# A change to a kernel

A Trainium2 kernel in raw Bass. Each change is traced through the code before it is run; then its result is given, and at the end why.

## The inputs

The reference program's inputs, by name, type and shape:

~~~text
L0_attn_x: float32 [8, 1024, 256]
L0_attn_W_attn: float32 [768, 256]
L0_attn_b_attn: float32 [768]
L0_attn_W_proj: float32 [256, 256]
L0_attn_b_proj: float32 [256]
L0_attn_rel_emb: float32 [32, 16]
L0_ffn_in_proj_w: float32 [768, 256]
L0_ffn_in_proj_b: float32 [768]
L0_ffn_out_proj_w: float32 [256, 256]
L0_ffn_out_proj_b: float32 [256]
L0_ffn_ln1_g: float32 [256]
L0_ffn_ln1_b: float32 [256]
L0_ffn_ln2_g: float32 [256]
L0_ffn_ln2_b: float32 [256]
L0_ffn_wg: float32 [256, 8]
L0_ffn_w1: float32 [8, 256, 1024]
L0_ffn_b1: float32 [8, 1024]
L0_ffn_w2: float32 [8, 1024, 256]
L0_ffn_b2: float32 [8, 256]
~~~

## The kernel

This version passes the check below. Parts that the changes do not touch are left out, as marked.

~~~python
from contextlib import ExitStack
import numpy as np
import concourse.bass as bass
from concourse import mybir
F32 = mybir.dt.float32
BF16 = mybir.dt.bfloat16
I32 = mybir.dt.int32
U32 = mybir.dt.uint32
ALU = mybir.AluOpType
ACT = mybir.ActivationFunctionType
AX = mybir.AxisListType
P = 128
B, T, C = 8, 1024, 256
S = B * T
KB = C // P
TILES = S // P
GT = 4
GW = GT * P
NG = TILES // GT
EPS = 1e-5
FH = 4
FD = C // FH
NE = 8
# ... lines 24 to 27 left out
HG = 4
# ... lines 29 to 39 left out
class Core:
# ... lines 41 to 44 left out
    def keep(self, name, shape, dt=F32):
        return self.ctx.enter_context(self.nc.sbuf_tensor(name, shape, dt))
class Phase(ExitStack):
    def __init__(self, core, name):
        super().__init__()
        self.core, self.name, self.sems = core, name, []
    def sb(self, name, shape, dt=F32):
        return self.enter_context(self.core.nc.sbuf_tensor(f"{self.name}_{name}", shape, dt))
    def sem(self, name):
        sem = self.enter_context(self.core.nc.semaphore(f"{self.name}_{name}"))
        self.sems.append(sem)
        return sem
# ... lines 57 to 59 left out
    def _clear(self):
        for sem in self.sems:
            self.core.nc.gpsimd.sem_clear(sem)
        self.core.nc.all_engine_barrier()
def wait_apart(eng, sem, value):
    eng.wait_ge(sem, value)
    if not isinstance(value, int):
        eng.nop(nofuse=True)
def row_bcast(ap_1d, n):
    return bass.AP(tensor=ap_1d.tensor, offset=ap_1d.offset, ap=[[0, P], [1, n]])
# ... lines 70 to 77 left out
def under(g, k):
    return isinstance(g, int) and g < k
def over(ap, count, at):
    return ap.unsqueeze(at).to_broadcast(list(ap.shape[:at]) + [count] + list(ap.shape[at:]))
def prepare_constants(core, d, relrow, neard, neardT):
    nc = core.nc
    core.ident = core.keep("ident", [P, P])
    core.identb = core.keep("identb", [P, P], BF16)
    core.mask = core.keep("mask", [P, 4 * P], BF16)
    core.before = core.keep("before", [P, P])
    core.ones = core.keep("ones", [P, P])
    core.winT = core.keep("winT", [P, KB, 3 * C])
    core.woutT = core.keep("woutT", [P, KB, C])
    core.wattnT = core.keep("wattnT", [P, KB, 3 * C])
    core.wprojT = core.keep("wprojT", [P, KB, C])
    core.wg = core.keep("wg", [P, KB, NE])
    core.rows = {k: core.keep("row_" + k, [P, C]) for k in
                 ("ffn_v", "ffn_out", "ln1_g", "ln1_b", "ln2_g", "ln2_b", "attn_v", "proj")}
# ... lines 96 to 101 stand in the diff
        wraw = ph.sb("wraw", [P, 16, C])
        hankel = ph.sb("hankel", [P, 2 * AH, 2 * P])
        toeplitz = ph.sb("toeplitz", [P, 2 * AH, 2 * P])
        flip = ph.sb("flip", [P, P])
        embT = ph.sb("embT", [AH, NBUCKET])
# ... lines 107 to 112 left out
        s_w, s_emb, s_rows, s_line, s_near, s_neard, s_flip = (
            ph.sem(x) for x in ("w", "emb", "rows", "line", "near", "neard", "flip"))
        s_pool, s_dve, s_ident, s_tps, s_tsb, s_linesb = (
            ph.sem(x) for x in ("pool", "dve", "ident", "tps", "tsb", "linesb"))
# ... lines 117 to 119 left out
        for m in range(2):
            jobs.append((6 + m, core.woutT, m * P))
# ... lines 122 to 127 left out
        def _(sp):
            for k, (name, at, n) in enumerate((("L0_ffn_in_proj_w", 0, 6), ("L0_ffn_out_proj_w", 6, 2),
                                               ("L0_attn_W_attn", 8, 6), ("L0_attn_W_proj", 14, 2))):
                sp.dma_start(wraw[:, at:at + n, :], d[name].rearrange("(m p) c -> p m c", p=P)).then_inc(s_w, 16)
            sp.dma_start(core.wg[:, :, :], d["L0_ffn_wg"].rearrange("(k p) e -> p k e", p=P)).then_inc(s_rows, 16)
            for dst, src, n in (("ffn_v", d["L0_ffn_in_proj_b"][2 * C:3 * C], C), ("ffn_out", d["L0_ffn_out_proj_b"], C),
                                ("ln1_g", d["L0_ffn_ln1_g"], C), ("ln1_b", d["L0_ffn_ln1_b"], C),
                                ("ln2_g", d["L0_ffn_ln2_g"], C), ("ln2_b", d["L0_ffn_ln2_b"], C),
                                ("attn_v", d["L0_attn_b_attn"][2 * C:3 * C], C), ("proj", d["L0_attn_b_proj"], C)):
                sp.dma_start(core.rows[dst][:, :], row_bcast(src, n)).then_inc(s_rows, 16)
# ... lines 138 to 144 left out
            for way in range(2):
                for h in range(AH):
                    src = bass.AP(tensor=relrow.tensor, offset=(h * 2 + way) * 3 * P, ap=[[1, P], [1, 2 * P]])
# ... lines 148 to 157 left out
        def _(pool):
            nc.gpsimd.memset(core.ident[:, :], 0.0).then_inc(s_pool, 1)
            nc.gpsimd.memset(core.ones[:, :], 1.0).then_inc(s_pool, 1)
# ... lines 161 to 172 left out
        def _(dve):
            n = [0]
            def link(ins):
                n[0] += 1
                ins.then_inc(s_dve, 1)
# ... lines 178 to 231 left out
def prepare_experts(core, d, w12d, b12d):
    nc = core.nc
    FB = FF // P
    with Phase(core, "experts") as ph:
        w12 = ph.sb("w12", [P, KB, NE * C])
        b12 = ph.sb("b12", [P, NE * C])
        s_kept = ph.sem("kept")
# ... lines 239 to 244 left out
        s_w = [ph.sem("w0"), ph.sem("w1")]
        s_b2, s_b1, s_tps, s_tsb, s_w12ps, s_w12sb, s_b1w, s_b12ps, s_b12sb = (
            ph.sem(x) for x in ("b2", "b1", "tps", "tsb", "w12ps", "w12sb", "b1w", "b12ps", "b12sb"))
# ... lines 248 to 268 left out
        def _(pe):
            def body(e, u):
                half = e // 2 if isinstance(e, int) else None
                pe.wait_ge(s_w[u], (e - u) * 16 + 32)
                for q in range(4):
                    if not under(e, 1):
                        pe.wait_ge(s_tsb, e * 4 - 3 + q)
                    for fb in range(2 * q, 2 * q + 2):
                        for k in range(KB):
                            at = (fb % 2 * KB + k) * P
                            mm = nc.tensor.transpose(core.ps[:, q, at:at + P], w1[:, u, k, fb * P:(fb + 1) * P],
                                                     core.ident[:, :])
# ... lines 281 to 297 left out
        def copy_w1T(eng, copy, e, q):
# ... lines 299 to 301 left out
            copy(w1T[:, 2 * q:2 * q + 2, :], core.ps[:, q, :].rearrange("p (f c) -> p f c", f=2)).then_inc(s_tsb, 1)
        @block.scalar
        def _(act):
            def body(e, u):
                act.wait_ge(s_w12ps, e + 1)
                nc.scalar.copy(w12[:, :, bass.ds(e * C, C)],
# ... lines 308 to 310 left out
        def _(dve):
            dve.wait_ge(s_b1, 16 * NE)
            dve.wait_ge(s_b2, 16)
            def body(e, u):
                if not under(e, 1):
                    dve.wait_ge(s_b12ps, e)
                nc.vector.tensor_copy(b1w[:, :, :], b1T[:, bass.ds(e, 1), :].rearrange("p o f -> p (o f)")
                                      .unsqueeze(2).to_broadcast([P, FB, P])).then_inc(s_b1w, 1)
                for q in range(4):
                    copy_w1T(dve, nc.vector.tensor_copy, e, q)
                dve.wait_ge(s_b12ps, e + 1)
# ... lines 322 to 328 stand in the diff
    with Phase(core, name) as ph:
        xin = ph.sb("xin", [P, 2, GT, C])
        xres = ph.sb("xres", [P, 2, GT, C])
        xT = ph.sb("xT", [P, 2, KB, GW])
        qT = ph.sb("qT", [P, 2, 2, GW])
        kT = ph.sb("kT", [P, 2, FH, GW])
        vv = ph.sb("vv", [P, 2, GT, C])
        prob = ph.sb("prob", [P, 2, FH, P])
        probT = ph.sb("probT", [P, FH * P])
# ... lines 338 to 344 stand in the diff
        xst, xmv, xve, xrs = ph.sb("xst", [P, GT, 6]), ph.sb("xmv", [P, GT, 2]), ph.sb("xve", [P, GT]), ph.sb("xrs", [P, GT])
        yst, ymv, yve, yrs = ph.sb("yst", [P, GT, 6]), ph.sb("ymv", [P, GT, 2]), ph.sb("yve", [P, GT]), ph.sb("yrs", [P, GT])
        s_load = [ph.sem("load0"), ph.sem("load1")]
# ... lines 348 to 359 stand in the diff
        @block.sync
        def _(sp):
            def store(n, u):
                sp.wait_ge(s_y1, n + 1)
                sp.dma_start(y1g[:, bass.ds(n * GT * C, GT * C)], y1[:, u, :, :].rearrange(
                    "p t c -> p (t c)")).then_inc(s_store[u], 16)
            def body(n, u):
                if not under(n, 2):
                    sp.wait_ge(s_xres, n - 1)
                    sp.wait_ge(s_xTps, 2 * n - 2)
                sp.dma_start(xin[:, u, :, :].rearrange("p t c -> p (t c)"),
                             xg[:, bass.ds(n * GT * C, GT * C)]).then_inc(s_load[u], 16)
                if not under(n, 3):
                    store(n - 3, 1 - u)
            groups(sp, NG, 4, 0, body)
            for n in range(NG - 3, NG):
                store(n, n % 2)
            for u in range(2):
# ... lines 378 to 400 stand in the diff
                elif j == 2:
                    pe.wait_ge(s_qsb, 2 * n + 2)
                else:
                    pe.wait_ge(s_ksb, 2 * n + 1)
                for k in range(KB):
                    mm = nc.tensor.matmul(bank[QK], core.winT[:, k, j * P:(j + 1) * P], xT[:, u, k, :],
                                          start=(k == 0), stop=(k == KB - 1))
                mm.then_inc(s_qkps, 1)
            def project_v(n, u, h):
                if h == 0:
                    if not under(n, 2):
                        pe.wait_ge(s_res, 2 * (n - 1))
                    elif n == 1:
# ... lines 414 to 419 left out
                for t in (2 * h, 2 * h + 1):
                    for k in range(KB):
                        mm = nc.tensor.matmul(bank[VY][:, (t % 2) * C:(t % 2 + 1) * C], xT[:, u, k, t * P:(t + 1) * P],
                                              core.winT[:, k, 2 * C:3 * C], start=(k == 0), stop=(k == KB - 1))
                mm.then_inc(s_vps, 1)
            def scores(n, u, t):
                if t == 0:
# ... lines 427 to 435 stand in the diff
                                          skip_group_check=True)
                mm.then_inc(s_sps, 1)
            def transpose_p(n, t):
                pe.wait_ge(s_pn, 4 * n + t + 1)
                if not (under(n, 1) and t < 1):
                    pe.wait_ge(s_pTsb, 4 * n + t)
                for h in range(FH):
                    mm = nc.tensor.transpose(bank[PT][:, h * P:(h + 1) * P], prob[:, t % 2, h, :], core.ident[:, :])
                mm.then_inc(s_pTps, 1)
            def weigh_v(n, u, t):
# ... lines 446 to 449 left out
                for h in range(FH):
                    a = h % 2 * FD
                    mm = nc.tensor.matmul(bank[OO][a:a + FD, (h // 2) * P:(h // 2 + 1) * P],
# ... lines 453 to 455 left out
            def project_out(n, h, last):
# ... lines 457 to 459 left out
                elif h == 0:
                    pe.wait_ge(s_res, 2 * n)
                else:
                    pe.wait_ge(s_res, 2 * n + 1)
                for t in (2 * h, 2 * h + 1):
                    for k in range(KB):
# ... lines 466 to 495 stand in the diff
            project_v(0, 0, 1)
            pe.wait_ge(s_kz, 1)
            def body(n, u):
                prev, nxt, nxt2 = exist(n)
                scores(n, u, 0)
# ... lines 501 to 506 stand in the diff
                if nxt:
                    project_qk(n + 1, 1 - u, 1)
# ... lines 509 to 514 stand in the diff
                scores(n, u, 3)
                transpose_p(n, 2)
                if nxt:
                    project_qk(n + 1, 1 - u, 3)
                weigh_v(n, u, 2)
# ... lines 520 to 539 stand in the diff
                act.wait_ge(s_negm, 4 * n + t + 1)
                for h in range(FH):
                    ins = nc.scalar.activation(prob[:, t % 2, h, :], bank[SC[t % 2]][:, h * P:(h + 1) * P], ACT.Exp,
# ... lines 543 to 556 stand in the diff
                    r = slice(a * FD, (a + 1) * FD)
                    ins = nc.scalar.activation(kT[r, u, 2 * (j - 2) + a, :], bank[QK][r, :], ACT.Identity,
                                               bias=core.ffn_qk_b[r, j:j + 1], scale=1.0)
                ins.then_inc(s_ksb, 1)
            def o_out(n, t):
# ... lines 562 to 567 stand in the diff
            k_out(0, 0, 2)
            k_out(0, 0, 3)
            def body(n, u):
# ... lines 571 to 592 stand in the diff
                dve.wait_ge(s_load[u], (n - u) * 8 + 16)
                for t in range(GT):
                    ins = nc.vector.bn_stats(xst[:, t, :], xin[:, u, t, :])
                ins.then_inc(s_xst, 1)
                wait_apart(dve, s_xst, n + 1)
                for t in range(GT):
                    ins = nc.vector.bn_aggr(xmv[:, t, :], xst[:, t, :])
                ins.then_inc(s_xmv, 1)
                dve.wait_ge(s_xmv, n + 1)
                nc.vector.tensor_scalar(xve[:, :], xmv[:, :, 1], EPS, None, ALU.add).then_inc(s_xve, 1)
            def x_norm(n, u):
                dve.wait_ge(s_xrs, n + 1)
                for t in range(GT):
                    ins = nc.vector.tensor_scalar(xin[:, u, t, :], xin[:, u, t, :], xmv[:, t, 0:1], xrs[:, t:t + 1],
                                                  ALU.subtract, ALU.mult)
                ins.then_inc(s_xn, 1)
            def y_stats(n):
                dve.wait_ge(s_res, 2 * n + 2)
                for t in range(GT):
                    ins = nc.vector.bn_stats(yst[:, t, :], res[:, t, :])
                ins.then_inc(s_yst, 1)
                wait_apart(dve, s_yst, n + 1)
                for t in range(GT):
                    ins = nc.vector.bn_aggr(ymv[:, t, :], yst[:, t, :])
                ins.then_inc(s_ymv, 1)
                dve.wait_ge(s_ymv, n + 1)
                nc.vector.tensor_scalar(yve[:, :], ymv[:, :, 1], EPS, None, ALU.add).then_inc(s_yve, 1)
            def y_norm(n, u):
# ... lines 621 to 627 stand in the diff
                ins.then_inc(s_yn, 1)
            def maxima(n, t):
                dve.wait_ge(s_sps, 4 * n + t + 1)
                nc.vector.tensor_reduce(negm[:, t % 2, :], bank[SC[t % 2]].rearrange("p (h c) -> p h c", h=FH),
                                        AX.X, ALU.max, negate=True).then_inc(s_negm, 1)
            def normalise(n, t):
# ... lines 634 to 641 stand in the diff
            def q_out(n, u, j):
                dve.wait_ge(s_qkps, 4 * n + j + 1)
                nc.vector.tensor_scalar(qT[:, u, j, :], bank[QK], core.ffn_qk_b[:, j:j + 1], FD ** -0.5,
                                        ALU.add, ALU.mult).then_inc(s_qsb, 1)
            def v_out(n, u, h):
                dve.wait_ge(s_vps, 2 * n + h + 1)
                nc.vector.tensor_tensor(vv[:, u, 2 * h:2 * h + 2, :], bank[VY].rearrange("p (t c) -> p t c", t=2),
                                        over(core.rows["ffn_v"][:, :], 2, 1), ALU.add).then_inc(s_vsb, 1)
            def y_out(n, u, h):
                dve.wait_ge(s_yps, 2 * n + h + 1)
                dve.wait_ge(s_xres, n + 1)
# ... lines 653 to 662 stand in the diff
            q_out(0, 0, 0)
            q_out(0, 0, 1)
            v_out(0, 0, 0)
            v_out(0, 0, 1)
            def body(n, u):
                prev, nxt, nxt2 = exist(n)
# ... lines 669 to 671 left out
                if prev:
                    y_out(n - 1, 1 - u, 1)
# ... lines 674 to 677 left out
                if prev:
                    y_stats(n - 1)
                if nxt:
                    q_out(n + 1, 1 - u, 1)
                maxima(n, 2)
                pT_out(n, 1)
# ... lines 684 to 689 stand in the diff
                if nxt2:
                    x_stats(n + 2, u)
                if nxt:
                    v_out(n + 1, 1 - u, 0)
                pT_out(n, 3)
# ... lines 695 to 702 stand in the diff
            y_out(NG - 1, (NG - 1) % 2, 1)
            y_stats(NG - 1)
            y_norm(NG - 1, (NG - 1) % 2)
            logits_out(NG - 1)
        @block.gpsimd
        def _(pool):
            def x_rstd(n):
                pool.wait_ge(s_xve, n + 1)
# ... lines 711 to 716 stand in the diff
                nc.gpsimd.tensor_tensor(y1[:, u, :, :], y1[:, u, :, :], over(core.rows["ln1_g"][:, :], GT, 1),
                                        ALU.mult).then_inc(s_ymul, 1)
            def y_shift(n, u):
                pool.wait_ge(s_ymul, n + 1)
                nc.gpsimd.tensor_tensor(y1[:, u, :, :], y1[:, u, :, :], over(core.rows["ln1_b"][:, :], GT, 1),
                                        ALU.add).then_inc(s_y1, 1)
            def x_bias(n, u):
# ... lines 724 to 726 left out
                nc.gpsimd.tensor_tensor(xres[:, u, :, :], xin[:, u, :, :], over(core.rows["ffn_out"][:, :], GT, 1),
                                        ALU.add).then_inc(s_xres, 1)
# ... lines 729 to 731 left out
            def body(n, u):
                prev, nxt, nxt2 = exist(n)
                if prev:
# ... lines 735 to 737 left out
                if nxt2:
# ... lines 739 to 745 left out
def route_dispatch(core, name, logits, y1d, x, disp, sent):
    nc = core.nc
    RING = 8
    AT = 2 * C
    srcs = [a.rearrange("(p t) c -> p t c", p=P) for a in (y1d, x)]
    with Phase(core, name) as ph:
        def tile(n, *shape, dt=F32):
            return ph.sb(n, [P, *shape], dt)
        mx, se, first, keep, loc, rank, drop, dscan, t2, t3 = (tile(n, TILES) for n in (
            "mx", "se", "first", "keep", "loc", "rank", "drop", "dscan", "t2", "t3"))
# ... lines 756 to 763 left out
        s_dve, s_iota, s_dif, s_ex, s_rt, s_base, s_drt, s_dbase = (ph.sem(x) for x in (
# ... lines 765 to 767 left out
        gate, number = tile("gate", TILES), tile("number", TILES, dt=I32)
        s_load = [ph.sem(f"load{i}") for i in range(RING)]
        s_sent = core.indirect[0:RING]
        s_number, s_pad, s_cols = ph.sem("number"), ph.sem("pad"), ph.sem("cols")
        bank = [core.ps[:, i, :] for i in range(8)]
# ... lines 773 to 782 left out
        def _(pool):
# ... lines 784 to 787 left out
            for n in range(NG):
                pool.wait_ge(s_cols, n + 1)
# ... lines 790 to 800 left out
        def _(pe):
            pe.wait_ge(s_rt, 1)
            nc.tensor.matmul(bank[0][:, 0:NE], core.before[:, :], rowtot[:, 0:NE], start=True, stop=True)
            nc.tensor.matmul(bank[1][:, 0:NE], core.ones[:, :], rowtot[:, 0:NE], start=True, stop=True).then_inc(s_base, 1)
# ... lines 805 to 807 left out
        def _(dve):
            n = [0]
            def link(ins):
                n[0] += 1
                ins.then_inc(s_dve, 1)
                dve.wait_ge(s_dve, n[0])
            V = nc.vector
            link(V.tensor_reduce(mx[:, :], logits[:, :, :], AX.X, ALU.max))
            V.tensor_tensor(dif[:, :, :], logits[:, :, :], over(mx[:, :], NE, 2), ALU.subtract).then_inc(s_dif, 1)
# ... lines 817 to 867 left out
            for n in range(NG):
                q, rows = n % RING, slice(n * GT, (n + 1) * GT)
# ... lines 870 to 873 left out
                V.tensor_copy(ring[:, q, :, AT + 1].bitcast(I32), number[:, rows]).then_inc(s_cols, 1)
def experts(core, name, disp, w12d, b12d, out, base):
    nc = core.nc
    RING = 8
    AT = 2 * C
    rows = disp.rearrange("(g p t) c -> g p (t c)", p=P, t=GT)
    with Phase(core, name) as ph:
        w12 = ph.sb("w12", [P, KB, NE * C])
        b12 = ph.sb("b12", [P, NE * C])
        s_w = ph.sem("w")
        xs = ph.sb("xs", [P, RING, GT, AT + 8])
        xT = ph.sb("xT", [P, 2, KB, GW])
# ... lines 886 to 889 left out
        s_load = [ph.sem(f"load{r}") for r in range(RING)]
        s_sent = core.indirect[8:8 + RING]
        s_tps, s_tsb, s_zps, s_sum, s_st, s_mv, s_ve, s_sd, s_inv, s_rs, s_norm, s_scaled, s_fin = (ph.sem(x) for x in (
            "tps", "tsb", "zps", "sum", "st", "mv", "ve", "sd", "inv", "rs", "norm", "scaled", "fin"))
        bank = [core.ps[:, i, :] for i in range(8)]
        block = ph.block()
        @block.sync
        def _(sp):
            for n in range(NG):
# ... lines 899 to 901 left out
                sp.dma_start(xs[:, r, :, :].rearrange("p t c -> p (t c)"), rows[n, :, :]).then_inc(s_load[r], 16)
# ... lines 903 to 938 left out
        def _(act):
            def xT_out(n):
                for k in range(KB):
# ... lines 942 to 944 left out
                    nc.scalar.copy(xT[:, n % 2, k, :], bank[2 * (n % 2) + k]).then_inc(s_tsb, 1)
# ... lines 946 to 948 left out
            def normalise(n):
                r = n % RING
                act.wait_ge(s_rs, n + 1)
                for t in range(GT):
                    ins = nc.scalar.activation(res[:, r, t, :], res[:, r, t, :], ACT.Identity,
                                               bias=nb[:, n % 2, t:t + 1], scale=rs[:, n % 2, t:t + 1])
                ins.then_inc(s_norm, 1)
# ... lines 956 to 964 left out
        def _(dve):
            def sums(n):
                r = n % RING
                dve.wait_ge(s_load[r], 16 * (n // RING + 1))
                for h in range(2):
                    dve.wait_ge(s_zps, 2 * n + h + 1)
                    for t in (2 * h, 2 * h + 1):
                        ins = nc.vector.scalar_tensor_tensor(
                            out=res[:, r, t, :], in0=bank[4 + 2 * (n % 2) + h][:, (t % 2) * C:(t % 2 + 1) * C],
                            scalar=xs[:, r, t, AT:AT + 1], in1=xs[:, r, t, 0:C], op0=ALU.mult, op1=ALU.add)
                    ins.then_inc(s_sum, 1)
                dve.wait_ge(s_sum, 2 * n + 2)
                for t in range(GT):
                    ins = nc.vector.bn_stats(st[:, t, :], res[:, r, t, :])
                ins.then_inc(s_st, 1)
                dve.wait_ge(s_st, n + 1)
                for t in range(GT):
                    ins = nc.vector.bn_aggr(mv[:, n % 2, t, :], st[:, t, :])
                ins.then_inc(s_mv, 1)
                dve.wait_ge(s_mv, n + 1)
                nc.vector.tensor_scalar(ve[:, n % 2, :], mv[:, n % 2, :, 1], EPS, None, ALU.add).then_inc(s_ve, 1)
            def factors(n):
# ... lines 987 to 991 left out
                nc.vector.scalar_tensor_tensor(out=nb[:, n % 2, :], in0=mv[:, n % 2, :, 0], scalar=-1.0,
                                               in1=rs[:, n % 2, :], op0=ALU.mult, op1=ALU.mult).then_inc(s_rs, 1)
            def scale(n):
                r = n % RING
                dve.wait_ge(s_norm, n + 1)
                nc.vector.tensor_tensor(res[:, r, :, :], res[:, r, :, :], over(core.rows["ln2_g"][:, :], GT, 1),
                                        ALU.mult).then_inc(s_scaled, 1)
                dve.wait_ge(s_scaled, n + 1)
                nc.vector.tensor_tensor(res[:, r, :, :], res[:, r, :, :], xs[:, r, :, C:2 * C], ALU.add).then_inc(s_fin, 1)
# ... lines 1001 to 1019 left out
def attention_qkv(core, x, qd, kd, vall):
    nc = core.nc
    rows = x.rearrange("(g t p) c -> g p t c", p=P, t=GT)
    with Phase(core, "qkv") as ph:
        xin = ph.sb("xin", [P, 2, GT, C])
        xT = ph.sb("xT", [P, 2, KB, GW])
# ... lines 1026 to 1028 left out
        s_load = [ph.sem("load0"), ph.sem("load1")]
        s_store = [ph.sem(f"store{j}") for j in range(4)]
        (s_xst, s_xmv, s_xve, s_xrs, s_xn, s_tps, s_tsb0, s_tsb1, s_qkps, s_f, s_hi, s_r, s_mid, s_lo, s_vps, s_vsb) = (
            ph.sem(x) for x in ("xst", "xmv", "xve", "xrs", "xn", "tps", "tsb0", "tsb1", "qkps", "f", "hi", "r",
                                "mid", "lo", "vps", "vsb"))
        bank = [core.ps[:, i, :] for i in range(8)]
        QK, V = (2, 3, 6, 7), (4, 5)
# ... lines 1036 to 1093 left out
        def _(act):
            def xT_out(n, u):
                act.wait_ge(s_tps, 2 * n + 1)
                nc.scalar.copy(xT[:, u, 0, :], bank[0]).then_inc(s_tsb0, 1)
            def high(n, j):
# ... lines 1099 to 1101 left out
                nc.scalar.copy(part[:, j, 0, :], f[:, j, :]).then_inc(s_hi, 1)
            def middle(n, j):
                act.wait_ge(s_r, 4 * n + j + 1)
                nc.scalar.copy(part[:, j, 1, :], f[:, j, :]).then_inc(s_mid, 1)
# ... lines 1106 to 1119 left out
        def _(dve):
            def x_stats(n, u):
                dve.wait_ge(s_load[u], (n - u) * 8 + 16)
                for t in range(GT):
                    ins = nc.vector.bn_stats(xst[:, t, :], xin[:, u, t, :])
                ins.then_inc(s_xst, 1)
                wait_apart(dve, s_xst, n + 1)
                for t in range(GT):
                    ins = nc.vector.bn_aggr(xmv[:, t, :], xst[:, t, :])
                ins.then_inc(s_xmv, 1)
                dve.wait_ge(s_xmv, n + 1)
                nc.vector.tensor_scalar(xve[:, :], xmv[:, :, 1], EPS, None, ALU.add).then_inc(s_xve, 1)
            def x_norm(n, u):
                dve.wait_ge(s_xrs, n + 1)
                for t in range(GT):
                    ins = nc.vector.tensor_scalar(xin[:, u, t, :], xin[:, u, t, :], xmv[:, t, 0:1], xrs[:, t:t + 1],
# ... lines 1136 to 1161 left out
            def body(n, u):
                nxt, nxt2 = exist(n)
# ... lines 1164 to 1220 left out
def attention_core(core, qd, kd, neard, neardT, lowd, vall):
    nc = core.nc
    NU = B * NHG
    HALF = QB // 2
    HW = HALF * P
# ... lines 1226 to 1255 left out
    with Phase(core, "attn") as ph:
        qst = ph.sb("qst", [KROWS, 3, 2, HG, HW], BF16)
        kst = ph.sb("kst", [KROWS, 3, HG, T], BF16)
        bias = ph.sb("bias", [P, HG, T])
# ... lines 1260 to 1262 left out
        oT = ph.sb("oT", [P, HW])
# ... lines 1264 to 1267 left out
        rinv = ph.sb("rinv", [P, 2, HALF, HG])
        s_load = [ph.sem(f"load{i}") for i in range(3)]
        s_bT = [ph.sem(f"bT{i}") for i in range(3)]
        s_near = [ph.sem(f"near{hh}") for hh in range(HG)]
        s_part = [ph.sem("part0"), ph.sem("part1")]
        s_lowd = [ph.sem("lowd0"), ph.sem("lowd1")]
        s_row = [ph.sem("row0"), ph.sem("row1")]
        s_fin = [ph.sem("fin0"), ph.sem("fin1")]
        (s_vz, s_one, s_vb, s_bz, s_lz, s_S, s_low, s_lowT, s_chain, s_ST, s_exp, s_PV, s_Osb, s_Y, s_rinv,
         s_marked, s_seed) = (
            ph.sem(x) for x in ("vz", "one", "vb", "bz", "lz", "S", "low", "lowT", "chain", "ST", "exp", "PV", "Osb",
# ... lines 1279 to 1291 left out
        def _(sp):
# ... lines 1293 to 1314 left out
            def rows(n, u, half):
# ... lines 1316 to 1341 left out
        def _(pe):
# ... lines 1343 to 1354 left out
            def tile(n, u, t):
# ... lines 1356 to 1360 left out
                if near:
                    pe.wait_ge(s_seed, SEEDED[NT] * n + SEEDED[t + 1])
                elif not (under(n, 1) and t < 2):
                    pe.wait_ge(s_exp, NT * n + t - 1)
                at = 0
                for k, (hh, j, qb, nb) in enumerate(pieces):
                    x = (qb - half * HALF) * P
                    mm = nc.tensor.matmul(tbank[t % 2][:, at:at + nb * P], kst[:, u, hh, j * P:(j + 1) * P],
                                          qst[:, u, half, hh, x:x + nb * P], start=(k == 0 and not near), stop=False,
                                          skip_group_check=True)
                    at += nb * P
                mm.then_inc(s_ST, 1)
            def weigh_v(n, u, g):
                pe.wait_ge(s_exp, NT * n + FIRST[g + 1])
# ... lines 1375 to 1399 left out
            for i in range(2):
                nc.tensor.matmul(tbank[i], core.identb[:, :], core.mask[:, :], start=True, stop=True).then_inc(s_marked, 1)
# ... lines 1402 to 1422 left out
        def _(act):
            def seed(n, u, t):
                pieces = TILE[t][4]
                if t == 0:
                    act.wait_ge(s_bT[u], (n - u) * 64 // 3 + 64 if isinstance(n, int) else (n - u) // 3 * 64 + 64)
                if not (under(n, 1) and t < 2):
                    act.wait_ge(s_exp, NT * n + t - 1)
                near = biasT[:, u, pieces[0][0], :]
                if all(near_block(*p[1:3]) for p in pieces):
                    nc.scalar.copy(tbank[t % 2].rearrange("p (a c) -> p a c", a=2), over(near[:, 0:2 * P], 2, 1)
                                   ).then_inc(s_seed, 1)
                else:
                    nc.scalar.copy(tbank[t % 2][:, 3 * P:4 * P], bias[:, 0, 0:P])
                    nc.scalar.copy(tbank[t % 2][:, 0:3 * P], near).then_inc(s_seed, 1)
            def exps(n, u, t):
# ... lines 1438 to 1442 left out
                nc.scalar.activation(probT[:, g % 2, i, 0:w], tbank[t % 2][:, 0:w], ACT.Exp, scale=-1.0
                                     ).then_inc(s_exp, 1)
# ... lines 1445 to 1449 left out
            def copy_o(n, half):
# ... lines 1451 to 1453 left out
                nc.scalar.copy(oT[:, :], obank[half]).then_inc(s_Osb, 1)
# ... lines 1455 to 1468 left out
        def _(dve):
# ... lines 1470 to 1486 left out
            def finish(n, half):
                dve.wait_ge(s_Y, 2 * n + half + 1)
                turned = obank[half].rearrange("p (i h d) -> p i h d", i=HALF, h=HG)
                nc.vector.reciprocal(rinv[:, half, :, :], turned[:, :, :, AD]).then_inc(s_rinv, 1)
                dve.wait_ge(s_rinv, 2 * n + half + 1)
                nc.vector.tensor_tensor(
# ... lines 1493 to 1495 left out
                    over(rinv[:, half, :, :].rearrange("p i h -> p (i h)"), AD, 2), ALU.mult).then_inc(s_fin[half], 1)
            nc.vector.memset(bias[:, :, 0:T - 2 * P], 0.0).then_inc(s_bz, 1)
# ... lines 1498 to 1555 left out
def attention_out(core, x, vall, out):
    nc = core.nc
    rows, outs = (a.rearrange("(g t p) c -> g p t c", p=P, t=GT) for a in (x, out))
    with Phase(core, "proj") as ph:
# ... lines 1560 to 1562 left out
        s_load = [ph.sem("load0"), ph.sem("load1")]
        s_store = [ph.sem("store0"), ph.sem("store1")]
        s_y, s_xb, s_tps, s_tsb0, s_tsb1, s_ops, s_osb = (ph.sem(x) for x in (
            "y", "xb", "tps", "tsb0", "tsb1", "ops", "osb"))
        bank = [core.ps[:, i, :] for i in range(8)]
# ... lines 1568 to 1586 left out
        def _(pe):
# ... lines 1588 to 1598 left out
            def body(n, u):
                if not (isinstance(n, int) and n == NG - 1):
# ... lines 1601 to 1614 left out
        def _(act):
            def yT_out(n, u):
                act.wait_ge(s_tps, 2 * n + 1)
                nc.scalar.copy(yT[:, u, 0, :], bank[2 * u]).then_inc(s_tsb0, 1)
            yT_out(0, 0)
            def body(n, u):
                if not (isinstance(n, int) and n == NG - 1):
                    yT_out(n + 1, 1 - u)
                act.wait_ge(s_osb, 2 * n + 2)
                act.dma_start(outs[bass.ds(n, 1), :, :, :].rearrange("o p t c -> p (o t) c"),
# ... lines 1625 to 1629 left out
        def _(dve):
            def yT_out(n, u):
                dve.wait_ge(s_tps, 2 * n + 2)
                nc.vector.tensor_copy(yT[:, u, 1, :], bank[2 * u + 1]).then_inc(s_tsb1, 1)
            yT_out(0, 0)
            def body(n, u):
                if not (isinstance(n, int) and n == NG - 1):
                    yT_out(n + 1, 1 - u)
                dve.wait_ge(s_load[u], (n - u) * 8 + 16)
                nc.vector.tensor_tensor(xr[:, u, :, :], xr[:, u, :, :], over(core.rows["proj"][:, :], GT, 1),
                                        ALU.add).then_inc(s_xb, 1)
                dve.wait_ge(s_xb, n + 1)
                for h in range(2):
                    dve.wait_ge(s_ops, 2 * n + h + 1)
                    nc.vector.tensor_tensor(xr[:, u, 2 * h:2 * h + 2, :],
                                            bank[4 + h].rearrange("p (t c) -> p t c", t=2),
                                            xr[:, u, 2 * h:2 * h + 2, :], ALU.add).then_inc(s_osb, 1)
            groups(dve, NG, 2, 2, body)
# ... lines 1648 to 1654 stand in the diff
    def scratch(name, shape, dt=F32):
        return nc.dram_tensor(name, shape, dt, kind="Internal").ap()
    x = d["L0_attn_x"].rearrange("b t c -> (b t) c")
    y = out.rearrange("b t c -> (b t) c")
    x1, x2, y1d = (scratch(n, (S, C)) for n in ("x1", "x2", "y1d"))
# ... lines 1660 to 1666 left out
    with ExitStack() as ctx:
        core = Core(nc, ctx)
        prepare_constants(core, d, relrow, neard, neardT)
        prepare_experts(core, d, w12d, b12d)
        ffn(core, "ffn1", x, y1d, disp, w12d, b12d, x1, 0)
# ... lines 1672 to 1676 left out
        ffn(core, "ffn2", x2, y1d, disp, w12d, b12d, y, 1)
# ... lines 1678 to 1698 left out
~~~

## The check

Each version is built for the chip and then run in the instruction-level simulator with its race detector on. The run must end, and the outputs must be finite and agree with the reference within bounds. A version can fail by a data race, a semaphore race, a deadlock, NaN or inf, wrong values, a read of memory that it has not written, or a refusal by the build. The simulator fills memory that was never written with NaN and refuses most reads of bytes that still belong to an earlier tile.

## Change 1, to the kernel above

~~~diff
--- before.py
+++ after.py
@@ -96,6 +96,9 @@
     core.ffn_qk_b = core.keep("ffn_qk_b", [P, 4])
     core.attn_qk_b = core.keep("attn_qk_b", [P, 4])
     core.mhalf = core.keep("mhalf", [P, GT])
+    core.gatew = core.keep("gatew", [P, 2 * KB, 32])
+    core.gate_in, core.gate_row = core.keep("gate_in", [P, 1]), core.keep("gate_row", [P, NE])
+    core.fourth = core.keep("fourth", [P, NE])
     starts = bucket_starts()
     order = [(b, s) for b, s in enumerate(starts) if s is not None]
     with Phase(core, "const") as ph:
@@ -322,7 +325,7 @@
                 nc.vector.tensor_tensor(b12[:, bass.ds(e * C, C)], core.ps[:, 5, 0:C], b2r[:, bass.ds(e * C, C)],
                                         ALU.add).then_inc(s_b12sb, 1)
             groups(dve, NE, 2, 0, body)
-def ffn_attention(core, name, x, y1d, logits):
+def ffn_attention(core, name, x, y1d, logits, first):
     nc = core.nc
     xg = x.rearrange("(p t) c -> p (t c)", p=P)
     y1g = y1d.rearrange("(p t) c -> p (t c)", p=P)
@@ -338,7 +341,10 @@
         oT = ph.sb("oT", [P, KB, GW])
         res = ph.sb("res", [P, GT, C])
         y1 = ph.sb("y1", [P, 2, GT, C])
-        y1T = ph.sb("y1T", [P, KB, GW])
+        lgT = ph.sb("lgT", [P, GW])
+        wback = ph.sb("wback", [P, KB, C])
+        cols = ph.sb("cols", [P, 6])
+        gh = ph.sb("gh", [P, KB, 2 * NE])
         negm = ph.sb("negm", [P, 2, FH])
         rsum = ph.sb("rsum", [P, 2, FH])
         rinv = ph.sb("rinv", [P, 2, FH])
@@ -348,12 +354,14 @@
         s_store = [ph.sem("store0"), ph.sem("store1")]
         (s_xst, s_xmv, s_xve, s_xrs, s_xn, s_xres, s_xTps, s_xTsb, s_qkps, s_qsb, s_ksb, s_vps, s_vsb,
          s_sps, s_negm, s_exp, s_rinv, s_pn, s_pTps, s_pTsb, s_ops, s_osb, s_yps, s_res, s_yst, s_ymv, s_yve, s_yrs,
-         s_yn, s_ymul, s_y1, s_yTps, s_yTsb, s_lgps, s_lgsb, s_kz) = (ph.sem(x) for x in (
+         s_yn, s_ymul, s_y1, s_gx, s_lgps, s_lgT, s_lgtr, s_lgsb, s_kz, s_seed) = (ph.sem(x) for x in (
             "xst", "xmv", "xve", "xrs", "xn", "xres", "xTps", "xTsb", "qkps", "qsb", "ksb", "vps", "vsb",
             "sps", "negm", "exp", "rinv", "pn", "pTps", "pTsb", "ops", "osb", "yps", "res", "yst", "ymv", "yve", "yrs",
-            "yn", "ymul", "y1", "yTps", "yTsb", "lgps", "lgsb", "kz"))
+            "yn", "ymul", "y1", "gx", "lgps", "lgT", "lgtr", "lgsb", "kz", "seed"))
+        s_back, s_wback, s_cols, s_gh, s_sums, s_zeros, s_centred, s_gps, s_gate = (ph.sem(x) for x in (
+            "back", "wback", "cols", "gh", "sums", "zeros", "centred", "gps", "gate"))
         bank = [core.ps[:, i, :] for i in range(8)]
-        TR, QK, VY, SC, PT, OO = (0, 1), 2, 3, (4, 5), 6, 7
+        TR, LG, QK, VY, SC, PT, OO = 0, 1, 2, 3, (4, 5), 6, 7
         def exist(n):
             return not under(n, 1), not isinstance(n, int) or n < NG - 1, not isinstance(n, int) or n < NG - 2
         block = ph.block()
@@ -378,23 +386,43 @@
                 sp.wait_ge(s_store[u], 16 * (NG // 2))
         @block.tensor
         def _(pe):
-            def transpose_x(n, u):
+            def gate_weights():
+                for i, row in enumerate(("ln1_g", "ln1_b", "ffn_out")):
+                    for k in range(KB):
+                        nc.tensor.matmul(bank[OO][:, 2 * i + k:2 * i + k + 1], core.rows[row][:, k * P:(k + 1) * P],
+                                         core.ident[:, 0:1], start=True, stop=True)
+                for k in range(KB):
+                    for j in range(KB):
+                        mm = nc.tensor.transpose(bank[PT][:, (2 * k + j) * P:(2 * k + j + 1) * P],
+                                                 core.woutT[:, j, k * P:(k + 1) * P], core.ident[:, :])
+                mm.then_inc(s_back, 1)
+                pe.wait_ge(s_gh, 4)
+                for k in range(KB):
+                    mm = nc.tensor.matmul(bank[LG][:, 0:2 * NE], core.ones[:, :], gh[:, k, :], start=(k == 0),
+                                          stop=(k == KB - 1))
+                mm.then_inc(s_sums, 1)
+                pe.wait_ge(s_wback, 1)
+                pe.wait_ge(s_centred, 1)
+                for j in range(KB):
+                    for k in range(KB):
+                        nc.tensor.matmul(bank[QK][:, j * NE:(j + 1) * NE], wback[:, k, j * P:(j + 1) * P],
+                                         core.gatew[:, k, 0:NE], start=(k == 0), stop=(k == KB - 1))
+                for k in range(KB):
+                    mm = nc.tensor.matmul(bank[VY][0:32, 0:1], core.gatew[:, k, :], cols[:, 4 + k:5 + k],
+                                          start=(k == 0), stop=(k == KB - 1))
+                mm.then_inc(s_gps, 1)
+            def transpose_x(n, u, k):
                 pe.wait_ge(s_xn, n + 1)
-                if not under(n, 3):
-                    pe.wait_ge(s_yTsb, 2 * (n - 2))
-                elif n:
-                    pe.wait_ge(s_xTsb, 2 * n)
-                for k in range(KB):
-                    for t in range(GT):
-                        mm = nc.tensor.transpose(bank[TR[k]][:, t * P:(t + 1) * P], xin[:, u, t, k * P:(k + 1) * P],
-                                                 core.ident[:, :])
-                    mm.then_inc(s_xTps, 1)
+                if not under(n, 1) or k:
+                    pe.wait_ge(s_xTsb, 2 * n + k)
+                for t in range(GT):
+                    mm = nc.tensor.transpose(bank[TR][:, t * P:(t + 1) * P], xin[:, u, t, k * P:(k + 1) * P],
+                                             core.ident[:, :])
+                mm.then_inc(s_xTps, 1)
             def project_qk(n, u, j):
                 if j == 0:
                     pe.wait_ge(s_xTsb, 2 * n + 2)
-                    if not under(n, 3):
-                        pe.wait_ge(s_lgsb, n - 2)
-                    elif n:
+                    if not under(n, 1):
                         pe.wait_ge(s_ksb, 2 * n)
                 elif j == 1:
                     pe.wait_ge(s_qsb, 2 * n + 1)
@@ -427,9 +455,7 @@
                     pe.wait_ge(s_qsb, 2 * n + 2)
                     pe.wait_ge(s_ksb, 2 * n + 2)
                 if not (under(n, 1) and t < 2):
-                    pe.wait_ge(s_exp, 4 * n + t - 1)
-                nc.tensor.matmul(bank[SC[t % 2]], core.identb[:, :], core.mask[:, :], start=True, stop=False,
-                                 skip_group_check=True)
+                    pe.wait_ge(s_seed, 4 * n + t - 1)
                 for h in range(FH):
                     mm = nc.tensor.matmul(bank[SC[t % 2]][:, h * P:(h + 1) * P], qT[:, u, h // 2, t * P:(t + 1) * P],
                                           kT[:, u, h, t * P:(t + 1) * P], start=False, stop=(h == FH - 1),
@@ -466,30 +492,33 @@
                         mm = nc.tensor.matmul(bank[VY][:, (t % 2) * C:(t % 2 + 1) * C], oT[:, k, t * P:(t + 1) * P],
                                               core.woutT[:, k, :], start=(k == 0), stop=(k == KB - 1))
                 mm.then_inc(s_yps, 1)
-            def transpose_y(n, u):
-                pe.wait_ge(s_y1, n + 1)
-                if isinstance(n, int) and n >= NG - 2:
-                    pe.wait_ge(s_yTsb, 2 * n)
-                else:
-                    pe.wait_ge(s_xTsb, 2 * (n + 3))
+            def gate_x(n, u):
+                if not under(n, 1):
+                    pe.wait_ge(s_lgsb, n)
                 for k in range(KB):
-                    for t in range(GT):
-                        mm = nc.tensor.transpose(bank[TR[k]][:, t * P:(t + 1) * P],
-                                                 y1[:, u, t, k * P:(k + 1) * P], core.ident[:, :])
-                    mm.then_inc(s_yTps, 1)
-            def gate_logits(n):
-                pe.wait_ge(s_yTsb, 2 * n + 2)
-                if isinstance(n, int) and n >= NG - 2:
-                    pe.wait_ge(s_lgsb, n)
-                else:
-                    pe.wait_ge(s_ksb, 2 * (n + 3))
+                    mm = nc.tensor.matmul(bank[LG][32 * k:32 * k + 32, :], core.gatew[:, k, :], xT[:, u, k, :],
+                                          start=True, stop=True)
+                mm.then_inc(s_gx, 1)
+            def gate_o(n):
+                for k in range(KB):
+                    mm = nc.tensor.matmul(bank[LG][64 + 32 * k:96 + 32 * k, :], core.gatew[:, KB + k, :], oT[:, k, :],
+                                          start=True, stop=True)
+                mm.then_inc(s_lgps, 1)
+            def gate_back(n):
+                pe.wait_ge(s_lgT, n + 1)
                 for t in range(GT):
-                    for k in range(KB):
-                        mm = nc.tensor.matmul(bank[QK][:, t * NE:(t + 1) * NE], y1T[:, k, t * P:(t + 1) * P],
-                                              core.wg[:, k, :], start=(k == 0), stop=(k == KB - 1))
-                mm.then_inc(s_lgps, 1)
-            transpose_x(0, 0)
-            transpose_x(1, 1)
+                    mm = nc.tensor.matmul(bank[LG][:, t * NE:(t + 1) * NE], lgT[:, t * P:(t + 1) * P], core.fourth[:, :],
+                                          start=True, stop=True)
+                mm.then_inc(s_lgtr, 1)
+            for i in range(2):
+                nc.tensor.matmul(bank[SC[i]], core.identb[:, :], core.mask[:, :], start=True, stop=True)
+            if first:
+                gate_weights()
+            for n in range(2):
+                for k in range(KB):
+                    transpose_x(n, n, k)
+            if first:
+                pe.wait_ge(s_gate, 1)
             for j in range(4):
                 project_qk(0, 0, j)
             project_v(0, 0, 0)
@@ -501,6 +530,7 @@
                 scores(n, u, 1)
                 if prev:
                     project_out(n - 1, 1, False)
+                    gate_o(n - 1)
                 if nxt:
                     project_qk(n + 1, 1 - u, 0)
                 transpose_p(n, 0)
@@ -509,6 +539,8 @@
                 weigh_v(n, u, 0)
                 scores(n, u, 2)
                 transpose_p(n, 1)
+                if prev:
+                    gate_back(n - 1)
                 if nxt:
                     project_qk(n + 1, 1 - u, 2)
                 weigh_v(n, u, 1)
@@ -520,20 +552,19 @@
                 if nxt:
                     project_v(n + 1, 1 - u, 0)
                 transpose_p(n, 3)
-                if prev:
-                    transpose_y(n - 1, 1 - u)
+                if nxt2:
+                    transpose_x(n + 2, u, 0)
                 weigh_v(n, u, 3)
+                gate_x(n, u)
                 project_out(n, 0, not nxt)
-                if prev:
-                    gate_logits(n - 1)
                 if nxt:
                     project_v(n + 1, 1 - u, 1)
                 if nxt2:
-                    transpose_x(n + 2, u)
+                    transpose_x(n + 2, u, 1)
             groups(pe, NG, 2, 2, body)
             project_out(NG - 1, 1, True)
-            transpose_y(NG - 1, (NG - 1) % 2)
-            gate_logits(NG - 1)
+            gate_o(NG - 1)
+            gate_back(NG - 1)
         @block.scalar
         def _(act):
             def exps(n, t):
@@ -543,14 +574,20 @@
                                                bias=negm[:, t % 2, h:h + 1], scale=1.0,
                                                accum_out=rsum[:, t % 2, h:h + 1])
                 ins.then_inc(s_exp, 1)
+            def seed(n, t):
+                act.wait_ge(s_exp, 4 * n + t - 1)
+                nc.scalar.copy(bank[SC[t % 2]], core.mask[:, :]).then_inc(s_seed, 1)
             def xT_out(n, u):
+                if not under(n, 2):
+                    act.wait_ge(s_gx, n - 1)
                 for k in range(KB):
                     act.wait_ge(s_xTps, 2 * n + k + 1)
-                    nc.scalar.copy(xT[:, u, k, :], bank[TR[k]]).then_inc(s_xTsb, 1)
-            def yT_out(n):
-                for k in range(KB):
-                    act.wait_ge(s_yTps, 2 * n + k + 1)
-                    nc.scalar.copy(y1T[:, k, :], bank[TR[k]]).then_inc(s_yTsb, 1)
+                    nc.scalar.copy(xT[:, u, k, :], bank[TR]).then_inc(s_xTsb, 1)
+            def lgT_out(n):
+                act.wait_ge(s_lgps, n + 1)
+                if not under(n, 1):
+                    act.wait_ge(s_lgtr, n)
+                nc.scalar.activation(lgT[:, :], bank[LG], ACT.Identity, bias=core.gate_in[:, :], scale=1.0).then_inc(s_lgT, 1)
             def k_out(n, u, j):
                 act.wait_ge(s_qkps, 4 * n + j + 1)
                 for a in range(2):
@@ -562,6 +599,10 @@
                 act.wait_ge(s_ops, 4 * n + t + 1)
                 nc.scalar.copy(oT[:, :, t * P:(t + 1) * P], bank[OO][:, 0:KB * P].rearrange(
                     "p (k c) -> p k c", k=KB)).then_inc(s_osb, 1)
+            if first:
+                act.wait_ge(s_back, 1)
+                nc.scalar.copy(wback[:, :, :].rearrange("p k c -> p (k c)"), bank[PT]).then_inc(s_wback, 1)
+                act.wait_ge(s_gate, 1)
             act.wait_ge(s_kz, 1)
             xT_out(0, 0)
             xT_out(1, 1)
@@ -571,22 +612,26 @@
                 prev, nxt, nxt2 = exist(n)
                 exps(n, 0)
                 exps(n, 1)
+                seed(n, 2)
+                if prev:
+                    lgT_out(n - 1)
                 o_out(n, 0)
+                seed(n, 3)
                 exps(n, 2)
                 if nxt:
                     k_out(n + 1, 1 - u, 2)
+                    seed(n + 1, 0)
                 o_out(n, 1)
                 exps(n, 3)
                 if nxt:
                     k_out(n + 1, 1 - u, 3)
+                    seed(n + 1, 1)
                 o_out(n, 2)
-                if prev:
-                    yT_out(n - 1)
                 o_out(n, 3)
                 if nxt2:
                     xT_out(n + 2, u)
             groups(act, NG, 2, 2, body)
-            yT_out(NG - 1)
+            lgT_out(NG - 1)
         @block.vector
         def _(dve):
             def x_stats(n, u):
@@ -621,7 +666,6 @@
                 dve.wait_ge(s_yrs, n + 1)
                 if not under(n, 2):
                     dve.wait_ge(s_store[u], (n - u) * 8)
-                    dve.wait_ge(s_yTps, 2 * (n - 1))
                 for t in range(GT):
                     ins = nc.vector.tensor_scalar(y1[:, u, t, :], res[:, t, :], ymv[:, t, 0:1], yrs[:, t:t + 1],
                                                   ALU.subtract, ALU.mult)
@@ -634,8 +678,10 @@
                 dve.wait_ge(s_exp, 4 * n + t + 1)
                 nc.vector.reciprocal(rinv[:, t % 2, :], rsum[:, t % 2, :]).then_inc(s_rinv, 1)
                 dve.wait_ge(s_rinv, 4 * n + t + 1)
-                nc.vector.tensor_tensor(prob[:, t % 2, :, :], prob[:, t % 2, :, :], over(rinv[:, t % 2, :], P, 2),
-                                        ALU.mult).then_inc(s_pn, 1)
+                for h in range(FH):
+                    ins = nc.vector.tensor_scalar(prob[:, t % 2, h, :], prob[:, t % 2, h, :], rinv[:, t % 2, h:h + 1], None,
+                                                  ALU.mult)
+                ins.then_inc(s_pn, 1)
             def pT_out(n, t):
                 dve.wait_ge(s_pTps, 4 * n + t + 1)
                 nc.vector.tensor_copy(probT[:, :], bank[PT]).then_inc(s_pTsb, 1)
@@ -653,10 +699,39 @@
                 nc.vector.tensor_tensor(res[:, 2 * h:2 * h + 2, :], bank[VY].rearrange("p (t c) -> p t c", t=2),
                                         xres[:, u, 2 * h:2 * h + 2, :], ALU.add).then_inc(s_res, 1)
             def logits_out(n):
-                dve.wait_ge(s_lgps, n + 1)
-                nc.vector.tensor_copy(logits[:, bass.ds(n * GT, GT), :], bank[QK][:, 0:GT * NE].rearrange(
-                    "p (t e) -> p t e", t=GT)).then_inc(s_lgsb, 1)
+                dve.wait_ge(s_lgtr, n + 1)
+                dve.wait_ge(s_yrs, n + 1)
+                for t in range(GT):
+                    ins = nc.vector.scalar_tensor_tensor(
+                        out=logits[:, bass.ds(n * GT + t, 1), :].rearrange("p t e -> p (t e)"),
+                        in0=bank[LG][:, t * NE:(t + 1) * NE], scalar=yrs[:, t:t + 1], in1=core.gate_row[:, :],
+                        op0=ALU.mult, op1=ALU.add)
+                ins.then_inc(s_lgsb, 1)
+            def gate_weights():
+                nc.vector.memset(core.gatew[:, :, :], 0.0).then_inc(s_zeros, 1)
+                nc.vector.memset(core.gate_in[:, :], 0.0).then_inc(s_zeros, 1)
+                nc.vector.tensor_reduce(core.fourth[:, :], core.ident[:, :].rearrange("p (g c) -> p c g", g=4)[:, 0:NE, :],
+                                        AX.X, ALU.add).then_inc(s_zeros, 1)
+                dve.wait_ge(s_back, 1)
+                nc.vector.tensor_copy(cols[:, :], bank[OO][:, 0:6]).then_inc(s_cols, 1)
+                dve.wait_ge(s_cols, 1)
+                for i in range(2):
+                    for k in range(KB):
+                        nc.vector.tensor_scalar(gh[:, k, i * NE:(i + 1) * NE], core.wg[:, k, :], cols[:, 2 * i + k:2 * i + k + 1],
+                                                None, ALU.mult).then_inc(s_gh, 1)
+                dve.wait_ge(s_gh, 4)
+                dve.wait_ge(s_zeros, 3)
+                dve.wait_ge(s_sums, 1)
+                for k in range(KB):
+                    ins = nc.vector.scalar_tensor_tensor(out=core.gatew[:, k, 0:NE], in0=bank[LG][:, 0:NE], scalar=-1.0 / C,
+                                                         in1=gh[:, k, 0:NE], op0=ALU.mult, op1=ALU.add)
+                nc.vector.tensor_copy(core.gate_row[:, :], bank[LG][:, NE:2 * NE]).then_inc(s_centred, 1)
+                dve.wait_ge(s_gps, 1)
+                nc.vector.tensor_copy(core.gatew[:, KB:2 * KB, 0:NE], bank[QK][:, 0:KB * NE].rearrange("p (k e) -> p k e", k=KB))
+                nc.vector.tensor_copy(core.gate_in[0:32, :], bank[VY][0:32, 0:1]).then_inc(s_gate, 1)
             nc.vector.memset(kT[:, :, :, :], 0.0).then_inc(s_kz, 1)
+            if first:
+                gate_weights()
             for n in range(2):
                 x_stats(n, n)
                 x_norm(n, n)
@@ -684,6 +759,8 @@
                 if prev:
                     y_norm(n - 1, 1 - u)
                 normalise(n, 2)
+                if prev:
+                    logits_out(n - 1)
                 maxima(n, 3)
                 pT_out(n, 2)
                 normalise(n, 3)
@@ -695,8 +772,6 @@
                 y_out(n, u, 0)
                 if nxt2:
                     x_norm(n + 2, u)
-                if prev:
-                    logits_out(n - 1)
                 if nxt:
                     v_out(n + 1, 1 - u, 1)
             groups(dve, NG, 2, 2, body)
@@ -711,6 +786,8 @@
                 nc.gpsimd.tensor_tensor(xrs[:, :], xve[:, :], core.mhalf[:, :], ALU.pow).then_inc(s_xrs, 1)
             def y_rstd(n):
                 pool.wait_ge(s_yve, n + 1)
+                if not under(n, 1):
+                    pool.wait_ge(s_lgsb, n)
                 nc.gpsimd.tensor_tensor(yrs[:, :], yve[:, :], core.mhalf[:, :], ALU.pow).then_inc(s_yrs, 1)
             def y_scale(n, u):
                 pool.wait_ge(s_yn, n + 1)
@@ -1648,7 +1725,7 @@
 def ffn(core, name, x, y1d, disp, w12d, b12d, out, turn):
     with Phase(core, name) as ph:
         logits = ph.sb("logits", [P, TILES, NE])
-        ffn_attention(core, name + "_a", x, y1d, logits)
+        ffn_attention(core, name + "_a", x, y1d, logits, turn == 0)
         route_dispatch(core, name + "_r", logits, y1d, x, disp, turn * 16 * TILES // 8)
         experts(core, name + "_e", disp, w12d, b12d, out, turn * 16 * TILES // 8)
 def macaron(nc, d, out):
~~~

### Trace

1. The hunks, in order.
   - Constants: adds the kept tiles `gatew` [P,4,32], `gate_in` [P,1], `gate_row` and `fourth` [P,8].
   - `ffn_attention` takes `first`. Tile `y1T` goes; `lgT`, `wback`, `cols` and `gh` come.
   - Semaphores: `s_yTps` and `s_yTsb` go; `s_gx`, `s_lgT`, `s_lgtr`, `s_seed` and nine setup ones come. `TR` becomes bank 0 only and `LG` is bank 1.
   - PE: `gate_weights`; `transpose_x` split per k; `project_qk` j=0 wait changed; `scores` loses its mask matmul and waits `s_seed`; `gate_x`, `gate_o` and `gate_back` replace `transpose_y` and `gate_logits`. Their places in `body` change too.
   - ACT: `seed`, `lgT_out`, an extra `s_gx` wait in `xT_out`, and the `wback` copy.
   - DVE: `y_norm` loses a wait, `normalise` becomes four `tensor_scalar`, `logits_out` is rewritten and moved, and `gate_weights` is added.
   - Pool: `y_rstd` waits `s_lgsb`. `ffn` passes `turn == 0`.

2. Space and operands. `y1T` was 4096 B per partition. `lgT` is 2048, `wback` 2048, `cols` 24, `gh` 128, and the kept tiles add 512+4+32+32 = 580. Growth is 732 B, which is small. Outputs of `gate_x` and `gate_o` start at partitions 0, 32, 64 and 96 with 32 stationary columns; the Trainium skill, on TensorE, names exactly those starts as column tiles. N = 512 fp32 fills one bank. `seed` reads bf16 and writes the PSUM bank, taken as fp32, which is a 4-byte write. Nothing here is illegal.

3. Setup for `first`. Can PE, DVE and ACT block each other?
   - PE fills OO and PT and raises `s_back` to 1.
   - DVE raises `s_zeros` to 3, copies `cols`, and raises `s_gh` to 4.
   - PE waits 4, writes LG and raises `s_sums`. DVE waits `s_sums` 1, writes `gatew[:, 0:2, 0:8]` and `gate_row`, and raises `s_centred`.
   - ACT copies PT to `wback` after `s_back`, which satisfies `pe.wait_ge(s_wback, 1)`.
   - PE writes QK and VY and raises `s_gps`. DVE copies both out and raises `s_gate`.
   - ACT and PE each wait `s_gate` 1 before `xT_out(0, 0)` and before `project_qk(0, 0, 0)`.
   
   Each wait has an earlier supplier. The PE wait also covers the reuse of QK and VY.

4. Setup values. `rows[...].T @ ident[:, 0:1]` picks row 0 of a broadcast tile, giving a column. `fourth[p, c]` sums `ident[p, 32g + c]`, so it is 1 where p mod 32 = c and adds the four quadrants. Columns 8 to 31 of `gatew` are zeroed under `s_zeros`. `gate_in` has zeros except 0:32, whose rows 8..31 come from zero `gatew` columns. The algebra is yrs times the centred product plus b·wg, as expected.

5. Seeding SC. Would a `start=False` matmul overwrite ACT's seed? The Trainium skill's PSUM page says ScalarE writes leave `has_written` unchanged, and a matmul accumulates where the bit is set. The two prologue matmuls with `start=True` write all 512 columns of each SC bank, so the bits are set, and no later `start=True` hits banks 4 and 5. That closes it.
   Counts: `seed(0,2)` makes 1 and `scores(0,2)` waits 1; `seed(0,3)` makes 2 and `scores(0,3)` waits 2; `seed(1,0)` makes 3 and `scores(1,0)` waits 4+0-1 = 3. In general `scores(n,1)` waits 4n, and 4n seeds exist after body n-1. ACT's `seed(n,3)` sits behind `o_out(n,0)`, whose `weigh_v(n,0)` is issued on PE before `scores(n,2)`. No cycle.

6. The LG chain. `gate_o(n-1)` follows `project_out(n-1,1)` and precedes `weigh_v(n,u,0)`, so `oT` is read before `o_out(n,0)` can rewrite it. `lgT_out(n-1)` waits `s_lgps` n, `gate_back(n-1)` waits `s_lgT` n, `logits_out(n-1)` waits `s_lgtr` n, and `gate_x(n)` waits `s_lgsb` n. `y_rstd(n)` waits `s_lgsb` n, which guards `yrs`. Removed waits: the `s_yTps` wait in `y_norm` protected the PE read of `y1`, and that read is gone. Ordered.

7. Prologue transposes. `transpose_x(0,0,0)` needs `s_xn` 1, (0,0,1) needs `s_xTsb` 1, (1,1,0) needs 2 and (1,1,1) needs 3. ACT runs `xT_out(0,0)` and `xT_out(1,1)`, whose copies supply them one by one. DVE's two prologue trips leave `s_xn` = 2. Fine.

8. The split transposes in `body`. The first half has moved up. PE order at trip n is now `transpose_p(n, 3)`, `transpose_x(n + 2, u, 0)`, `weigh_v(n, u, 3)`, `gate_x(n, u)`, `project_out(n, 0, not nxt)`. Previously the transpose came after `project_out(n, 0, ...)`. Does its input exist by then? Its first line is `pe.wait_ge(s_xn, n + 1)` with argument n+2, so it waits `s_xn` ≥ n+3. At n = 0 that is 3, against 2 from the prologue.

9. Who raises `s_xn` to 3? Only `x_norm`, by `ins.then_inc(s_xn, 1)`. DVE order at trip n, contiguous across the printed lines, is `x_stats(n + 2, u)`, `v_out(n + 1, 1 - u, 0)`, `pT_out(n, 3)`, `y_out(n, u, 0)`, `x_norm(n + 2, u)`. Could an earlier left-out line call it? It would stand ahead of `x_stats(n + 2, u)`, whose statistics it needs, and `dve.wait_ge(s_xrs, n + 3)` would block there. So it comes after `y_out(n, u, 0)`.

10. What does `y_out(0, 0, 0)` need? `dve.wait_ge(s_yps, 2 * n + h + 1)` = 1. `s_yps` is raised by `mm.then_inc(s_yps, 1)` at the end of `project_out`. The first such call is `project_out(0, 0, ...)` in body 0, because `project_out(n - 1, 1, False)` runs only if `prev`. That call is behind `transpose_x(2, 0, 0)` on PE.
    The cycle: PE waits `s_xn` 3; DVE must finish `y_out(0,0,0)` before `x_norm(2,0)`; `y_out` waits `s_yps` 1; `s_yps` 1 needs a matmul PE has not reached. `nxt2` is true at n = 0, since NG = 64/4 = 16. Each engine's waits block its own later instructions, so no timing escapes it.

11. Is the middle the same? At trip n, `s_xn` is n+2 and `s_yps` is 2n, against waits of n+3 and 2n+1. The cycle would recur for every n ≤ 13. The second half, `transpose_x(n + 2, u, 1)`, remains after `project_out` and would be fine.

12. The remaining places. `xT_out(n+2)` waits `s_gx` n+1, from `gate_x(n)`, also behind the blocked transpose but not part of the cycle. `normalise` with four per-head scalars is the same product and needs only `s_rinv`. `project_qk` j=0 waits `s_ksb` 2n, so QK has been read.

13. Weighing. No race, unwritten read or illegal operand was found ahead of this point. The certain fault is the PE/DVE cycle in the first trip of the first FFN attention phase, on every schedule. The forecast is a deadlock.

Verdict before the run: it deadlocks (chance of passing: 3 in 100).

### Result

The version deadlocked.

~~~text
DeadlockException: Deadlock detected!
simulate(): machine quiescent with 10 timeline(s) still parked — deadlock:
  Core 0: DVE waits for PE, PE waits for DVE.
  The program has branches, so an instruction said to be still to come may never run.
  Core 0: DVE is stuck at I-2333 (EventSemaphore, just before kernel.py:699): ffn1_a_yps (Sem167) is 0 and must be >= 1. PE I-1132 (Matmult, kernel.py:492) would add 1, but comes 16 instructions after I-1113, where PE is stuck; 11 more instructions would add to it.
  Core 0: PE is stuck at I-1113 (EventSemaphore, just before kernel.py:419): ffn1_a_xn (Sem149) is 2 and must be >= 3. DVE I-2339 (TensorScalarPtr, kernel.py:651) would add 1, but comes 5 instructions after I-2333, where DVE is stuck; 3 more instructions would add to it.
  Core 0: SP is stuck at I-892 (DMACopy, kernel.py:372): ffn1_a_y1 (Sem175) is 0 and must be >= 1. PL I-2975 (TensorTensor, kernel.py:798) would add 1, but comes 2 instructions after I-2971, where PL is stuck; 5 more instructions would add to it.
  Core 0: PL is stuck at I-2971 (TensorTensor, kernel.py:791): ffn1_a_yve (Sem171) is 0 and must be >= 1. DVE I-2378 (TensorScalarPtr, kernel.py:664) would add 1, b
~~~

## Trying a fix

Step 10 found this cycle: PE I-1113 holds ffn1_a_xn at 2 against 3, and DVE I-2333 holds ffn1_a_yps at 0 against 1. The repair must put the k=0 transpose behind project_out(n, 0, not nxt); placing it just before the k=1 transpose also keeps the shared bank's order.

~~~diff
--- before.py
+++ after.py
@@ -553,6 +553,4 @@
                     project_v(n + 1, 1 - u, 0)
                 transpose_p(n, 3)
-                if nxt2:
-                    transpose_x(n + 2, u, 0)
                 weigh_v(n, u, 3)
                 gate_x(n, u)
@@ -561,4 +559,5 @@
                     project_v(n + 1, 1 - u, 1)
                 if nxt2:
+                    transpose_x(n + 2, u, 0)
                     transpose_x(n + 2, u, 1)
             groups(pe, NG, 2, 2, body)
~~~

project_out(n, 0, not nxt) now raises s_yps to 2n+1 before PE waits for s_xn n+3, so y_out and then x_norm can run. The k=1 transpose waits for s_xTsb 2n+5; xT_out supplies it after gate_x(n) has raised s_gx to n+1, and weigh_v(n, u, 3) has already released o_out(n, 3). No count or tile changes. The remaining risk is a second fault that the early stop hid, in the gate path or at a left-out wait. Chance of passing: 85 in 100.

The patched version passed the check.

The run confirms that, with both halves behind `project_out(n, 0, not nxt)`, the check passes and nothing hidden shows; the patched version was not run on a chip. The patch cures the fault. It gives up the early place of the k=0 half and the work that stood between the halves, so PE meets the `s_xTsb` wait right after that half. The code shows DVE's order of `y_out` and `x_norm` as the other edge, so the try's word "must" is too strong: the cycle needs both edges, and the patch removes one of them.

## Why change 1 failed

A wait stops all later instructions of its own engine, so a wait may not stand ahead of work, on its own engine, that the awaited increment itself depends on. The rule comes from the code and the message. Before the change the whole transpose stood after `project_out(n, 0, not nxt)`, which released `y_out` and then `x_norm`. A chip would hang too; the Trainium skill on debugging hangs lists unsatisfiable semaphore waits as a cause.

The trace in hindsight. The forecast of a deadlock was right, and steps 8 to 10, which decided it, hold. Step 9 argued in part about left-out DVE lines; the message settles that the needed increment comes 5 instructions after the stuck DVE wait. The recurrence in step 11 was never reached. The seed banks of step 5, the LG chain of step 6 and the operands of step 2 are unchanged in the patched version, so the check accepts them; the chip side of the seeding rests on the Trainium skill's PSUM page, not on a run.

To carry over. When an instruction that waits is moved earlier on one engine, find the producer of what it waits for and check that neither the producer nor anything ahead of it waits, directly or through further engines, for work that now stands behind the moved wait.
